# A change to a kernel

A Trainium2 kernel in Tile for eight cores. Each change is traced through the code before it is run; then its result is given, and at the end why.

## The reference

~~~python
import numpy as np
import jax
import jax.numpy as jnp
def _softmax(x, axis=-1):
    return jax.nn.softmax(x, axis=axis)
def _gelu(x):
    return jax.nn.gelu(x, approximate=True)
def _silu(x):
    return jax.nn.silu(x)
def _sigmoid(x):
    return jax.nn.sigmoid(x)
def _layernorm(x, axis=-1, eps=1e-5):
    m = jnp.mean(x, axis=axis, keepdims=True)
    v = jnp.var(x, axis=axis, keepdims=True)
    return (x - m) / jnp.sqrt(v + eps)
def _scatter_add(tgt, idx, src, axis=0):
    return tgt.at[idx].add(src)
def _segment_sum(src, seg, n):
    return jax.ops.segment_sum(src, seg, n)
kernel_name = 'mk_conv_seq_d1_conv_nhwc96_fe286c'
def setup_float32(seed: int = 0):
    np.random.seed(seed)
    _w = jnp.asarray
    def _rec_inputs():
        import jax
        import jax.numpy as jnp
        _gk = jax.random.key(0)
        x = -9.26e-05 + 0.9999 * jax.random.normal(jax.random.fold_in(_gk, 1), (8, 512, 96, 96), jnp.float32)
        return x
    x = _rec_inputs()
    def _L0_conv_setup():
        import jax, jax.numpy as jnp
        import numpy as np
        B, C, H, W = (8, 512, 96, 96)
        CQ = C // 8
        NEG = jnp.float32(1e+30)
        ks = jax.random.split(jax.random.key(0), 8)
        s = 0.05
        return {'x': jax.random.normal(ks[0], (B, C, H, W), jnp.float32), 'Wq': jax.random.normal(ks[1], (CQ, C), jnp.float32) * s, 'bq': jnp.zeros((CQ,), jnp.float32), 'Wk': jax.random.normal(ks[2], (CQ, C), jnp.float32) * s, 'bk': jnp.zeros((CQ,), jnp.float32), 'Wv': jax.random.normal(ks[3], (C, C), jnp.float32) * s, 'bv': jnp.zeros((C,), jnp.float32), 'gamma': jnp.full((1,), 0.1, jnp.float32)}
    _L0_conv_all = _L0_conv_setup()
    _L0_conv_in = {k: v for k, v in _L0_conv_all.items() if k in ('Wq', 'bq', 'Wk', 'bk', 'Wv', 'bv', 'gamma', )}
    del _L0_conv_all
    return {
        "x": x,
        "L0_conv_Wq": _L0_conv_in["Wq"],
        "L0_conv_bq": _L0_conv_in["bq"],
        "L0_conv_Wk": _L0_conv_in["Wk"],
        "L0_conv_bk": _L0_conv_in["bk"],
        "L0_conv_Wv": _L0_conv_in["Wv"],
        "L0_conv_bv": _L0_conv_in["bv"],
        "L0_conv_gamma": _L0_conv_in["gamma"],
    }
def reference_float32(x, L0_conv_Wq, L0_conv_bq, L0_conv_Wk, L0_conv_bk, L0_conv_Wv, L0_conv_bv, L0_conv_gamma):
    import jax
    import jax.numpy as jnp
    def _L0_conv_ref(x, Wq, bq, Wk, bk, Wv, bv, gamma):
        import jax, jax.numpy as jnp
        import numpy as np
        B, C, H, W = (8, 512, 96, 96)
        CQ = C // 8
        NEG = jnp.float32(1e+30)
        q = jnp.einsum('oc,bchw->bohw', Wq, x) + bq[None, :, None, None]
        k = jnp.einsum('oc,bchw->bohw', Wk, x) + bk[None, :, None, None]
        v = jnp.einsum('oc,bchw->bohw', Wv, x) + bv[None, :, None, None]
        energy_H = jnp.einsum('bchw,bcgw->bhwg', q, k)
        eye = jnp.eye(H, dtype=x.dtype)
        energy_H = energy_H - NEG * eye[None, :, None, :]
        energy_W = jnp.einsum('bchw,bchv->bhwv', q, k)
        att = jax.nn.softmax(jnp.concatenate([energy_H, energy_W], axis=-1), axis=-1)
        att_H, att_W = (att[..., :H], att[..., H:])
        out_H = jnp.einsum('bcgw,bhwg->bchw', v, att_H)
        out_W = jnp.einsum('bchv,bhwv->bchw', v, att_W)
        return gamma * (out_H + out_W) + x
    def _gn(v, G=32, eps=1e-5):
        B_, H_, W_, C_ = v.shape
        g = v.reshape(B_, H_, W_, G, C_ // G)
        m = jnp.mean(g, axis=(1, 2, 4), keepdims=True)
        s = jnp.var(g, axis=(1, 2, 4), keepdims=True)
        return ((g - m) / jnp.sqrt(s + eps)).reshape(v.shape)
    def _ln_c(v, eps=1e-6):
        m = jnp.mean(v, axis=-1, keepdims=True)
        s = jnp.var(v, axis=-1, keepdims=True)
        return (v - m) / jnp.sqrt(s + eps)
    def _ln_t(v, eps=1e-5):
        m = jnp.mean(v, axis=-1, keepdims=True)
        s = jnp.var(v, axis=-1, keepdims=True)
        return (v - m) / jnp.sqrt(s + eps)
    def _to_tokens(v):
        B_, H_, W_, C_ = v.shape
        return v.reshape(B_, H_ * W_, C_)
    def _from_tokens(t, like):
        return t.reshape(like.shape)
    x = _L0_conv_ref(x, L0_conv_Wq, L0_conv_bq, L0_conv_Wk, L0_conv_bk, L0_conv_Wv, L0_conv_bv, L0_conv_gamma)
    return x
_drawn_inputs = setup_float32
def setup_float32(seed=0):
    import zlib
    import numpy as np
    out = dict(_drawn_inputs(seed))
    spreads = {'L0_conv_bq': (0.0, 0.321), 'L0_conv_bk': (0.0, 0.8), 'L0_conv_bv': (0.0, 0.8)}
    factors = {}
    for name, (base, spread) in spreads.items():
        noise = np.random.default_rng([zlib.crc32(name.encode()), seed]).standard_normal(out[name].shape)
        drawn = base * np.exp(spread * noise) if base else spread * noise
        out[name] = jnp.asarray(drawn.astype(out[name].dtype))
    for name, factor in factors.items():
        out[name] = (out[name] * factor).astype(out[name].dtype)
    return out
def setup_inputs():
    return {k: jnp.asarray(v).astype(jnp.bfloat16) for k, v in setup_float32(0).items()}
def reference(**inputs):
    out = reference_float32(**{k: v.astype(jnp.float32) for k, v in inputs.items()})
    return jax.tree.map(lambda v: v.astype(jnp.bfloat16), out)
~~~

## The kernel

This version passes the check below.

~~~python
import concourse.bass as bass
from concourse import mybir
from concourse.libnrt import (
    PhysicalAddress,
    get_dma_mask_from_physical,
    logical_to_physical_core_id,
)
from concourse.masks import make_identity
BF = mybir.dt.bfloat16
F32 = mybir.dt.float32
ACT = mybir.ActivationFunctionType
ALU = mybir.AluOpType
AX = mybir.AxisListType
C = 512
H = 96
HW = H * H
P = 128
KC = C // P
R8 = 8
NBLK = H // R8
RING = 3
def input_shard_spec():
    return {"x": (("core_a", "core_b", "hbm"), None, None, None)}
class Funnel:
    def __init__(self, tc, cc, ring):
        self.tc, self.cc, self.ring = tc, cc, ring
        self.recv = cc.sems[: len(ring)]
        self.credit = cc.sems[len(ring) : 2 * len(ring)]
    def send(self, k, src):
        tc, cc = self.tc, self.cc
        nb = len(self.ring)
        s = k % nb
        buf = self.ring[s]
        for arm in tc.SwitchCoreId([mybir.EngineType.Pool], n=128):
            rank = arm.logical % 8
            base = arm.logical - rank
            phys = [logical_to_physical_core_id(base + r, arm.node_id_4) for r in range(8)]
            masks = {r: get_dma_mask_from_physical(phys[r], phys[0]) for r in range(1, 8)}
            if rank == 0:
                if k == 0:
                    cc.wait_entry_barrier(synchronizes=[b[:] for b in self.ring])
                if k >= nb:
                    cc.remote_sem_update_broadcast(self.credit[s], release=[buf[:]])
                    cc.wait_inc(self.credit[s], 2, block_collective=True)
                total = sum(bin(m).count("1") for m in masks.values())
                cc.wait_inc(self.recv[s], total, acquire=[buf[:]])
            else:
                pa = PhysicalAddress.from_phys(phys[0], node_id=arm.node_id_4)
                if k >= nb:
                    cc.wait_inc(self.credit[s], 2, block_collective=True)
                cc.remote_dma(
                    buf[:, rank - 1, :],
                    src,
                    remote_sem=self.recv[s],
                    pid=pa.pnc,
                    routing_id=pa.rid,
                    dma_engine_mask=masks[rank],
                )
        return buf
def kernel(tc, ins, outs):
    nc = tc.nc
    out = outs[0]
    x_in = ins["x"]
    is0 = nc.partition_id() == 0
    with (
        tc.sbuf_pool(name="main", bufs=1) as mp,
        tc.sbuf_pool(name="vt", bufs=3) as vtp,
        tc.psum_pool(name="psA", bufs=2) as psA,
        tc.psum_pool(name="psB", bufs=3) as psB,
        tc.psum_pool(name="psS", bufs=1) as psS,
    ):
        x = [mp.tile([P, HW], BF, name=f"x{k}") for k in range(KC)]
        eH = mp.tile([H, HW], BF, name="eH")
        eW = mp.tile([H, HW], BF, name="eW")
        vrowA = mp.tile([P, HW], BF, name="vrowA")
        vcol = mp.tile([P, HW], BF, name="vcol")
        wvT = mp.tile([P, KC, C], BF, name="wvT")
        ident = mp.tile([P, P], BF, name="ident")
        identf = mp.tile([H, H], F32, name="identf")
        negI = mp.tile([H, H], BF, name="negI")
        mask4 = mp.tile([H, 4, H], BF, name="mask4")
        ones = mp.tile([P, 4 * H], BF, name="ones")
        gam = mp.tile([P, 1], F32, name="gam")
        gbv = mp.tile([P, KC], F32, name="gbv")
        fb = mp.tile([H, 2, H], BF, name="fb")
        fHT = mp.tile([H, H], BF, name="fHT")
        def psa():
            return psA.tile([P, 2, 512], F32, name="a")
        def psb(dt=F32):
            return psB.tile([P, 512 if dt == F32 else 1024], dt, name="b")
        def blk4(ap):
            return ap[:, :, 0 : 4 * H].rearrange("p b (r w) -> p b r w", r=4)
        def colview(t, h0, n, np_=P):
            return t[0:np_, :].rearrange("p (w h) -> p h w", h=H)[:, h0 : h0 + n, :]
        with tc.sbuf_pool(name="ph1", bufs=1) as p1:
            AC = p1.tile([P, HW], BF, name="AC")
            BC = p1.tile([P, HW], BF, name="BC")
            QB = [p1.tile([P, R8 * H], BF, name=f"QB{i}") for i in range(2)]
            KB = [p1.tile([P, R8 * H], BF, name=f"KB{i}") for i in range(2)]
            wqkT = p1.tile([P, KC, P], BF, name="wqkT")
            brow = p1.tile([P, P], BF, name="brow")
            MT = [p1.tile([H, H], BF, name=f"MT{i}") for i in range(3)]
            mH = p1.tile([H, H], BF, name="mH")
            mW = p1.tile([H, H], BF, name="mW")
            mWT = p1.tile([H, H], BF, name="mWT")
            S2 = p1.tile([H, 2, H], F32, name="S2")
            sW = p1.tile([H, H], F32, name="sW")
            d1 = p1.tile([H, H], F32, name="d1")
            d2 = p1.tile([H, 2, H], F32, name="d2")
            wg = p1.tile([H, 2, H], F32, name="wg")
            rS = p1.tile([H, H], F32, name="rS")
            g16 = p1.tile([P, 1], BF, name="g16")
            bv16 = p1.tile([P, KC], BF, name="bv16")
            wqk_nat = vcol[:, 0:C]
            nc.scalar.dma_start(out=wqk_nat[0:64, :], in_=ins["L0_conv_Wq"][:, :])
            nc.scalar.dma_start(out=wqk_nat[64:128, :], in_=ins["L0_conv_Wk"][:, :])
            for rb in range(6):
                for k in range(KC):
                    nc.sync.dma_start(
                        out=x[k][:, rb * 1536 : (rb + 1) * 1536],
                        in_=x_in[0, k * P : (k + 1) * P, rb * 16 : (rb + 1) * 16].rearrange("c h w -> c (h w)"),
                    )
            nc.vector.memset(brow[:], 0.0)
            nc.scalar.dma_start(out=brow[0:1, 0:64], in_=ins["L0_conv_bq"][:].unsqueeze(0))
            nc.scalar.dma_start(out=brow[0:1, 64:128], in_=ins["L0_conv_bk"][:].unsqueeze(0))
            wv_nat = vcol[:, C : C + KC * C].rearrange("p (o c) -> p o c", o=KC)
            nc.scalar.dma_start(out=wv_nat, in_=ins["L0_conv_Wv"][:, :].rearrange("(o p) c -> p o c", p=P))
            with nc.allow_non_contiguous_dma(reason="small per-partition vectors"):
                nc.scalar.dma_start(out=g16[:], in_=ins["L0_conv_gamma"][:].unsqueeze(0).to_broadcast([P, 1]))
                nc.scalar.dma_start(out=bv16[:], in_=ins["L0_conv_bv"][:].rearrange("(k p) -> p k", p=P))
            make_identity(nc, ident[:])
            nc.vector.memset(ones[:], 1.0)
            nc.vector.tensor_scalar(negI[:], ident[0:H, 0:H], -1.0, None, ALU.mult)
            nc.vector.tensor_copy(out=identf[:], in_=ident[0:H, 0:H])
            for r in range(4):
                nc.vector.tensor_scalar(mask4[:, r, :], ident[0:H, 0:H], -1e30, None, ALU.mult)
            for t in MT:
                nc.vector.memset(t[:], 0.0)
            for t in (*QB, *KB):
                nc.vector.memset(t[64:128, :], 0.0)
            nc.vector.memset(AC[64:128, :].bitcast(F32), 0.0)
            nc.gpsimd.memset(BC[64:128, :].bitcast(F32), 0.0)
            nc.vector.tensor_copy(out=gam[:], in_=g16[:])
            nc.vector.tensor_scalar(gbv[:], bv16[:], gam[:, 0:1], None, ALU.mult)
            t = psb(BF)
            for k in range(KC):
                nc.tensor.transpose(t[:, k * P : (k + 1) * P], wqk_nat[:, k * P : (k + 1) * P], ident[:])
            nc.vector.tensor_copy(out=wqkT[:], in_=t[:, 0 : KC * P].rearrange("p (k c) -> p k c", k=KC))
            for k in range(KC):
                t = psb(BF)
                for o in range(KC):
                    nc.tensor.transpose(t[:, o * P : (o + 1) * P], wv_nat[:, o, k * P : (k + 1) * P], ident[:])
                nc.vector.tensor_scalar(wvT[:, k, :], t[:, 0:C], gam[:, 0:1], None, ALU.mult)
            S = psS.tile([H, 2, H], F32, name="S")
            def emax(i, q, k, m, masked, c0):
                ps = psa()
                for b in range(2):
                    if masked:
                        nc.tensor.matmul(ps[0:H, b, 0 : 4 * H], ident[0:H, 0:H], mask4[:].rearrange("p r w -> p (r w)"), start=True, stop=False)
                    for r in range(4):
                        j = b * 4 + r
                        nc.tensor.matmul(ps[0:H, b, r * H : (r + 1) * H], q[:, (c0 + j) * H : (c0 + j + 1) * H], k[:, (c0 + j) * H : (c0 + j + 1) * H], start=not masked, stop=not masked or r == 3)
                nc.vector.tensor_reduce(m[:, i * R8 : (i + 1) * R8].rearrange("p (b r) -> p b r", b=2), blk4(ps[0:H]), AX.X, ALU.max)
                tp = psb(BF)
                nc.tensor.transpose(tp[0:R8, 0:H], m[:, i * R8 : (i + 1) * R8], ident[0:H, 0:H])
                mt = MT[i % 3]
                nc.scalar.copy(mt[0:R8, :], tp[0:R8, 0:H])
                return mt
            def eexp(i, q, k, mt, e, masked, c0, half):
                ps = psa()
                for b in range(2):
                    if masked:
                        nc.tensor.matmul(ps[0:H, b, 0 : 4 * H], ident[0:H, 0:H], mask4[:].rearrange("p r w -> p (r w)"), start=True, stop=False)
                    for r in range(4):
                        j = b * 4 + r
                        sl = slice((c0 + j) * H, (c0 + j + 1) * H)
                        nc.tensor.matmul(ps[0:H, b, r * H : (r + 1) * H], k[:, sl], q[:, sl], start=not masked, stop=False)
                        nc.tensor.matmul(ps[0:H, b, r * H : (r + 1) * H], negI[:, j : j + 1].to_broadcast([H, H]), mt[:], start=False, stop=not masked or r == 3)
                nc.scalar.activation(e[:, i * R8 * H : (i + 1) * R8 * H].rearrange("p (b x) -> p b x", b=2), ps[0:H, :, 0 : 4 * H], ACT.Exp)
                for j in range(R8):
                    col = i * R8 + j
                    nc.tensor.matmul(S[:, half, col : col + 1], e[:, col * H : (col + 1) * H], ones[0:H, 0:1], start=True, stop=True)
            def project_v(c, vrow, b4):
                ps = psb()
                for k in range(KC):
                    nc.tensor.matmul(ps[:, 0 : 4 * H], wvT[:, k, c * P : (c + 1) * P], x[k][:, b4 * 4 * H : (b4 + 1) * 4 * H], start=k == 0, stop=k == KC - 1)
                nc.scalar.activation(vrow[:, b4 * 4 * H : (b4 + 1) * 4 * H], ps[:, 0 : 4 * H], ACT.Identity, bias=gbv[:, c : c + 1])
                nc.vector.tensor_scalar(colview(vcol, b4 * 4, 4), ps[:, 0 : 4 * H].rearrange("p (r w) -> p r w", r=4), gbv[:, c : c + 1], None, ALU.add)
            for i in range(NBLK):
                ps = psa()
                for b in range(2):
                    t0 = (i * 2 + b) * 4 * H
                    for k in range(KC):
                        nc.tensor.matmul(ps[:, b, 0 : 4 * H], wqkT[:, k, :], x[k][:, t0 : t0 + 4 * H], start=k == 0, stop=False)
                    nc.tensor.matmul(ps[:, b, 0 : 4 * H], brow[:], ones[:], start=False, stop=True)
                q, k = QB[i % 2], KB[i % 2]
                nc.scalar.copy(q[0:64, :].rearrange("p (b x) -> p b x", b=2), ps[0:64, :, 0 : 4 * H])
                nc.vector.tensor_copy(out=k[0:64, :].rearrange("p (b x) -> p b x", b=2), in_=ps[64:128, :, 0 : 4 * H])
                nc.gpsimd.tensor_copy(out=colview(AC, i * R8, R8, 64), in_=q[0:64, :].rearrange("p (h w) -> p h w", h=R8))
                nc.gpsimd.tensor_copy(out=colview(BC, i * R8, R8, 64), in_=k[0:64, :].rearrange("p (h w) -> p h w", h=R8))
                mt = emax(i, q, k, mW, False, 0)
                eexp(i, q, k, mt, eW, False, 0, 1)
                project_v(0, vrowA, 2 * i)
                project_v(0, vrowA, 2 * i + 1)
            tp = psb(BF)
            nc.tensor.transpose(tp[0:H, 0:H], mW[:], ident[0:H, 0:H])
            nc.scalar.copy(mWT[:], tp[0:H, 0:H])
            nc.scalar.copy(sW[:], S[:, 1, :])
            tp = psb()
            nc.tensor.transpose(tp[0:H, 0:H], sW[:], identf[:])
            nc.scalar.copy(S2[:, 1, :], tp[0:H, 0:H])
            for i in range(NBLK):
                mt = emax(i, AC, BC, mH, True, i * R8)
                eexp(i, AC, BC, mt, eH, True, i * R8, 0)
            nc.vector.tensor_tensor(d1[:], mH[:], mWT[:], ALU.subtract)
            nc.vector.tensor_scalar(d2[:, 0, :], d1[:], 0.0, None, ALU.min)
            nc.vector.tensor_scalar(d2[:, 1, :], d1[:], -1.0, 0.0, ALU.mult, ALU.min)
            nc.scalar.activation(wg[:], d2[:], ACT.Exp)
            nc.scalar.copy(S2[:, 0, :], S[:, 0, :])
            nc.vector.tensor_tensor(S2[:], S2[:], wg[:], ALU.mult)
            nc.vector.tensor_tensor(d1[:], S2[:, 0, :], S2[:, 1, :], ALU.add)
            nc.vector.reciprocal(rS[:], d1[:])
            nc.vector.tensor_tensor(fb[:], wg[:], rS[:].unsqueeze(1).to_broadcast([H, 2, H]), ALU.mult)
            tp = psb(BF)
            nc.tensor.transpose(tp[0:H, 0:H], fb[:, 0, :], ident[0:H, 0:H])
            nc.scalar.copy(fHT[:], tp[0:H, 0:H])
        def normalise(i, e, f):
            ps = psa()
            for j in range(R8):
                nc.tensor.matmul(ps[0:H, j // 4, (j % 4) * H : (j % 4 + 1) * H], ident[0:H, i * R8 + j : i * R8 + j + 1].to_broadcast([H, H]), f, start=True, stop=True)
            sl = e[:, i * R8 * H : (i + 1) * R8 * H].rearrange("p (b x) -> p b x", b=2)
            nc.vector.tensor_tensor(sl, sl, ps[0:H, :, 0 : 4 * H], ALU.mult)
        with tc.sbuf_pool(name="ph2", bufs=1, reuse_waits="tile") as p2:
            vrowB = p2.tile([P, HW], BF, name="vrowB")
            ring = [p2.tile([P, 7, R8 * H], BF, name=f"ring{i}") for i in range(RING)]
            vrows = [vrowA, vrowB]
            with tc.collective(replica_groups=[list(range(8))], shared_outs=[b[:] for b in ring], sems=2 * RING) as cc:
                fn = Funnel(tc, cc, ring)
                def attend(v, i, e):
                    tp = psb(BF)
                    for j in range(R8):
                        nc.tensor.transpose(tp[0:H, j * P : (j + 1) * P], v[:, (i * R8 + j) * H : (i * R8 + j + 1) * H], ident[:])
                    vt = vtp.tile([H, R8, P], BF, name="vt")
                    nc.scalar.copy(vt[:].rearrange("p r c -> p (r c)"), tp[0:H, :])
                    ps = psa()
                    for j in range(R8):
                        col = i * R8 + j
                        nc.tensor.matmul(ps[:, j // 4, (j % 4) * H : (j % 4 + 1) * H], vt[:, j, :], e[:, col * H : (col + 1) * H], start=True, stop=True)
                    return ps
                for c in range(KC):
                    vrow = vrows[c % 2]
                    if c > 0:
                        for b4 in range(24):
                            project_v(c, vrow, b4)
                    for i in range(NBLK):
                        if c == 0:
                            normalise(i, eH, fHT[:])
                        ps = attend(vcol, i, eH)
                        nc.vector.tensor_tensor(
                            vcol[:, i * R8 * H : (i + 1) * R8 * H].rearrange("p (b r h) -> p b r h", b=2, r=4),
                            blk4(ps),
                            x[c][:].rearrange("p (h w) -> p w h", h=H)[:, i * R8 : (i + 1) * R8, :].rearrange("p (b r) h -> p b r h", b=2),
                            ALU.add,
                        )
                    for i in range(NBLK):
                        if c == 0:
                            normalise(i, eW, fb[:, 1, :])
                        ps = attend(vrow, i, eW)
                        sl = vrow[:, i * R8 * H : (i + 1) * R8 * H]
                        nc.vector.tensor_tensor(
                            sl.rearrange("p (b r w) -> p b r w", b=2, r=4),
                            blk4(ps),
                            colview(vcol, i * R8, R8).rearrange("p (b r) w -> p b r w", b=2),
                            ALU.add,
                        )
                        buf = fn.send(c * NBLK + i, sl)
                        hs = slice(i * R8, (i + 1) * R8)
                        cs = slice(c * P, (c + 1) * P)
                        nc.sync.dma_start(cond=is0, cond_hint=True, out=out[0, cs, hs].rearrange("c h w -> c (h w)"), in_=sl)
                        nc.sync.dma_start(cond=is0, cond_hint=True, out=out[1:8, cs, hs].rearrange("b c h w -> c b (h w)"), in_=buf[:])
~~~

## The check

Each version is built for the chip and then run in the instruction-level simulator with its race detector on. The run must end, and the outputs must be finite and agree with the reference within bounds. A version can fail by a data race, a semaphore race, a deadlock, NaN or inf, wrong values, a read of memory that it has not written, or a refusal by the build. The simulator fills memory that was never written with NaN and refuses most reads of bytes that still belong to an earlier tile. Tile gives a tile its slot at its first write; tiles of one tag take their slots in the order in which the code first writes them, while other ready work may be reordered; a deadlock over slots is found when the kernel is built.

## Change 1, to the kernel above

~~~diff
--- before.py
+++ after.py
@@ -19,6 +19,7 @@
 R8 = 8
 NBLK = H // R8
 RING = 3
+LOOKAHEAD = 1
 def input_shard_spec():
     return {"x": (("core_a", "core_b", "hbm"), None, None, None)}
 class Funnel:
@@ -26,7 +27,7 @@
         self.tc, self.cc, self.ring = tc, cc, ring
         self.recv = cc.sems[: len(ring)]
         self.credit = cc.sems[len(ring) : 2 * len(ring)]
-    def send(self, k, src):
+    def send(self, k, total_rounds, src):
         tc, cc = self.tc, self.cc
         nb = len(self.ring)
         s = k % nb
@@ -39,9 +40,11 @@
             if rank == 0:
                 if k == 0:
                     cc.wait_entry_barrier(synchronizes=[b[:] for b in self.ring])
-                if k >= nb:
-                    cc.remote_sem_update_broadcast(self.credit[s], release=[buf[:]])
-                    cc.wait_inc(self.credit[s], 2, block_collective=True)
+                ahead = k + LOOKAHEAD
+                if nb <= ahead < total_rounds:
+                    a = ahead % nb
+                    cc.remote_sem_update_broadcast(self.credit[a], release=[self.ring[a][:]])
+                    cc.wait_inc(self.credit[a], 2, block_collective=True)
                 total = sum(bin(m).count("1") for m in masks.values())
                 cc.wait_inc(self.recv[s], total, acquire=[buf[:]])
             else:
@@ -62,56 +65,126 @@
     out = outs[0]
     x_in = ins["x"]
     is0 = nc.partition_id() == 0
+    B8 = R8 * H
     with (
         tc.sbuf_pool(name="main", bufs=1) as mp,
         tc.sbuf_pool(name="vt", bufs=3) as vtp,
-        tc.psum_pool(name="psA", bufs=2) as psA,
-        tc.psum_pool(name="psB", bufs=3) as psB,
-        tc.psum_pool(name="psS", bufs=1) as psS,
+        tc.sbuf_pool(name="stage", bufs=2) as stp,
+        tc.psum_pool(name="psA", bufs=3) as psA,
+        tc.psum_pool(name="psB", bufs=2) as psB,
     ):
         x = [mp.tile([P, HW], BF, name=f"x{k}") for k in range(KC)]
         eH = mp.tile([H, HW], BF, name="eH")
         eW = mp.tile([H, HW], BF, name="eW")
-        vrowA = mp.tile([P, HW], BF, name="vrowA")
-        vcol = mp.tile([P, HW], BF, name="vcol")
+        vcolA = mp.tile([P, HW], BF, name="vcolA")
+        slots = [mp.tile([P, B8], BF, name=f"vrow{i}") for i in range(NBLK)]
         wvT = mp.tile([P, KC, C], BF, name="wvT")
         ident = mp.tile([P, P], BF, name="ident")
-        identf = mp.tile([H, H], F32, name="identf")
-        negI = mp.tile([H, H], BF, name="negI")
-        mask4 = mp.tile([H, 4, H], BF, name="mask4")
-        ones = mp.tile([P, 4 * H], BF, name="ones")
-        gam = mp.tile([P, 1], F32, name="gam")
         gbv = mp.tile([P, KC], F32, name="gbv")
-        fb = mp.tile([H, 2, H], BF, name="fb")
-        fHT = mp.tile([H, H], BF, name="fHT")
+        fW = mp.tile([H, H], BF, name="fW")
+        idh = ident[0:H, 0:H]
         def psa():
             return psA.tile([P, 2, 512], F32, name="a")
-        def psb(dt=F32):
+        def psb(dt=BF):
             return psB.tile([P, 512 if dt == F32 else 1024], dt, name="b")
-        def blk4(ap):
-            return ap[:, :, 0 : 4 * H].rearrange("p b (r w) -> p b r w", r=4)
+        def two(ap):
+            return ap.rearrange("p (b x) -> p b x", b=2)
+        def four(ap):
+            return ap.rearrange("p (b r w) -> p b r w", b=2, r=4)
+        def blk(t, i):
+            return t[:, i * B8 : (i + 1) * B8]
+        def pblk(ps, n=P):
+            return ps[0:n, :, 0 : 4 * H]
+        def pblk4(ps, n=P):
+            return pblk(ps, n).rearrange("p b (r w) -> p b r w", r=4)
+        def psub(ps, j, n=P):
+            return ps[0:n, j // 4, (j % 4) * H : (j % 4 + 1) * H]
         def colview(t, h0, n, np_=P):
             return t[0:np_, :].rearrange("p (w h) -> p h w", h=H)[:, h0 : h0 + n, :]
+        def bc8(ap):
+            return ap.unsqueeze(2).to_broadcast([H, R8, H])
+        def v_matmul(c, i):
+            ps = psa()
+            for b in range(2):
+                t0 = (i * 2 + b) * 4 * H
+                for k in range(KC):
+                    nc.tensor.matmul(ps[:, b, 0 : 4 * H], wvT[:, k, c * P : (c + 1) * P], x[k][:, t0 : t0 + 4 * H], start=k == 0, stop=k == KC - 1)
+            return ps
+        def v_unit(c, i, vcol, slot):
+            ps = v_matmul(c, i)
+            nc.scalar.copy(colview(vcol, i * R8, R8).rearrange("p (b r) w -> p b r w", b=2), pblk4(ps))
+            if slot is not None:
+                if c == 0:
+                    nc.scalar.copy(two(slot[:]), pblk(ps))
+                else:
+                    nc.vector.tensor_copy(out=two(slot[:]), in_=pblk(ps))
+        def transpose_rows(v):
+            tp = psb()
+            for j in range(R8):
+                nc.tensor.transpose(tp[0:H, j * P : (j + 1) * P], v[:, j * H : (j + 1) * H], ident[:])
+            vt = vtp.tile([H, R8, P], BF, name="vt")
+            nc.scalar.copy(vt[:].rearrange("p r c -> p (r c)"), tp[0:H, :])
+            return vt
+        def direct_rows(c, i):
+            ps = psa()
+            for j in range(R8):
+                t0 = (i * R8 + j) * H
+                for k in range(KC):
+                    nc.tensor.matmul(ps[0:H, j // 4, (j % 4) * P : (j % 4 + 1) * P], x[k][:, t0 : t0 + H], wvT[:, k, c * P : (c + 1) * P], start=k == 0, stop=k == KC - 1)
+            vt = vtp.tile([H, R8, P], BF, name="vt")
+            nc.scalar.copy(vt[:].rearrange("p (b r) c -> p b (r c)", b=2), ps[0:H])
+            return vt
+        def apply(vt, e, i):
+            ps = psa()
+            for j in range(R8):
+                col = i * R8 + j
+                nc.tensor.matmul(psub(ps, j), vt[:, j, :], e[:, col * H : (col + 1) * H], start=True, stop=True)
+            return ps
+        def h_out(c, i, vcol, vt):
+            ps = apply(vt, eH, i)
+            nc.vector.scalar_tensor_tensor(
+                four(blk(vcol, i)),
+                pblk4(ps),
+                gbv[:, c : c + 1],
+                x[c][:].rearrange("p (h w) -> p w h", h=H)[:, i * R8 : (i + 1) * R8, :].rearrange("p (b r) h -> p b r h", b=2),
+                ALU.add,
+                ALU.add,
+            )
+        def transpose_e(e, i):
+            tp = psb()
+            for j in range(R8):
+                nc.tensor.transpose(tp[0:H, j * H : (j + 1) * H], e[:, (i * R8 + j) * H : (i * R8 + j + 1) * H], idh)
+            nc.scalar.copy(blk(e, i), tp[0:H, 0:B8])
+        def subtract(ps, nm):
+            for b in range(2):
+                nc.tensor.matmul(
+                    ps[0:H, b, 0 : 4 * H], idh, nm[:, b * 4 : b * 4 + 4].unsqueeze(2).to_broadcast([H, 4, H]), start=False, stop=True, skip_group_check=True
+                )
         with tc.sbuf_pool(name="ph1", bufs=1) as p1:
-            AC = p1.tile([P, HW], BF, name="AC")
-            BC = p1.tile([P, HW], BF, name="BC")
-            QB = [p1.tile([P, R8 * H], BF, name=f"QB{i}") for i in range(2)]
-            KB = [p1.tile([P, R8 * H], BF, name=f"KB{i}") for i in range(2)]
+            QC = p1.tile([P, HW], BF, name="QC")
+            KN = p1.tile([P, HW], BF, name="KN")
+            QB = [p1.tile([P, B8], BF, name=f"QB{i}") for i in range(3)]
             wqkT = p1.tile([P, KC, P], BF, name="wqkT")
-            brow = p1.tile([P, P], BF, name="brow")
-            MT = [p1.tile([H, H], BF, name=f"MT{i}") for i in range(3)]
-            mH = p1.tile([H, H], BF, name="mH")
-            mW = p1.tile([H, H], BF, name="mW")
-            mWT = p1.tile([H, H], BF, name="mWT")
-            S2 = p1.tile([H, 2, H], F32, name="S2")
+            identf = p1.tile([H, H], F32, name="identf")
+            mask4 = p1.tile([H, 4 * H], BF, name="mask4")
+            b16 = p1.tile([P, 1], BF, name="b16")
+            bqk = p1.tile([P, 1], F32, name="bqk")
+            g16 = p1.tile([P, 1], BF, name="g16")
+            gam = p1.tile([P, 1], F32, name="gam")
+            bv16 = p1.tile([P, KC], BF, name="bv16")
+            nmW = p1.tile([H, H], BF, name="nmW")
+            nmWT = p1.tile([H, H], BF, name="nmWT")
             sW = p1.tile([H, H], F32, name="sW")
-            d1 = p1.tile([H, H], F32, name="d1")
-            d2 = p1.tile([H, 2, H], F32, name="d2")
-            wg = p1.tile([H, 2, H], F32, name="wg")
+            sWT = p1.tile([H, H], F32, name="sWT")
+            nmH = p1.tile([H, H], BF, name="nmH")
+            nm = p1.tile([H, H], BF, name="nm")
+            dW = p1.tile([H, H], F32, name="dW")
+            wW = p1.tile([H, H], F32, name="wW")
+            sH = p1.tile([H, H], F32, name="sH")
             rS = p1.tile([H, H], F32, name="rS")
-            g16 = p1.tile([P, 1], BF, name="g16")
-            bv16 = p1.tile([P, KC], BF, name="bv16")
-            wqk_nat = vcol[:, 0:C]
+            fWT = p1.tile([H, H], BF, name="fWT")
+            wqk_nat = vcolA[:, 0:C]
+            wv_nat = vcolA[:, C : C + KC * C].rearrange("p (o c) -> p o c", o=KC)
             nc.scalar.dma_start(out=wqk_nat[0:64, :], in_=ins["L0_conv_Wq"][:, :])
             nc.scalar.dma_start(out=wqk_nat[64:128, :], in_=ins["L0_conv_Wk"][:, :])
             for rb in range(6):
@@ -120,161 +193,206 @@
                         out=x[k][:, rb * 1536 : (rb + 1) * 1536],
                         in_=x_in[0, k * P : (k + 1) * P, rb * 16 : (rb + 1) * 16].rearrange("c h w -> c (h w)"),
                     )
-            nc.vector.memset(brow[:], 0.0)
-            nc.scalar.dma_start(out=brow[0:1, 0:64], in_=ins["L0_conv_bq"][:].unsqueeze(0))
-            nc.scalar.dma_start(out=brow[0:1, 64:128], in_=ins["L0_conv_bk"][:].unsqueeze(0))
-            wv_nat = vcol[:, C : C + KC * C].rearrange("p (o c) -> p o c", o=KC)
-            nc.scalar.dma_start(out=wv_nat, in_=ins["L0_conv_Wv"][:, :].rearrange("(o p) c -> p o c", p=P))
             with nc.allow_non_contiguous_dma(reason="small per-partition vectors"):
+                nc.scalar.dma_start(out=b16[0:64, :], in_=ins["L0_conv_bq"][:].unsqueeze(1))
+                nc.scalar.dma_start(out=b16[64:128, :], in_=ins["L0_conv_bk"][:].unsqueeze(1))
+                nc.scalar.dma_start(out=wv_nat, in_=ins["L0_conv_Wv"][:, :].rearrange("(o p) c -> p o c", p=P))
                 nc.scalar.dma_start(out=g16[:], in_=ins["L0_conv_gamma"][:].unsqueeze(0).to_broadcast([P, 1]))
                 nc.scalar.dma_start(out=bv16[:], in_=ins["L0_conv_bv"][:].rearrange("(k p) -> p k", p=P))
             make_identity(nc, ident[:])
-            nc.vector.memset(ones[:], 1.0)
-            nc.vector.tensor_scalar(negI[:], ident[0:H, 0:H], -1.0, None, ALU.mult)
-            nc.vector.tensor_copy(out=identf[:], in_=ident[0:H, 0:H])
-            for r in range(4):
-                nc.vector.tensor_scalar(mask4[:, r, :], ident[0:H, 0:H], -1e30, None, ALU.mult)
-            for t in MT:
-                nc.vector.memset(t[:], 0.0)
-            for t in (*QB, *KB):
-                nc.vector.memset(t[64:128, :], 0.0)
-            nc.vector.memset(AC[64:128, :].bitcast(F32), 0.0)
-            nc.gpsimd.memset(BC[64:128, :].bitcast(F32), 0.0)
-            nc.vector.tensor_copy(out=gam[:], in_=g16[:])
-            nc.vector.tensor_scalar(gbv[:], bv16[:], gam[:, 0:1], None, ALU.mult)
-            t = psb(BF)
+            for t in QB:
+                nc.vector.memset(t[64:128, :].bitcast(F32), 0.0)
+            nc.vector.memset(KN[64:128, 0 : 4 * B8].bitcast(F32), 0.0)
+            nc.gpsimd.memset(KN[64:128, 4 * B8 : HW].bitcast(F32), 0.0)
+            nc.gpsimd.memset(QC[64:128, :].bitcast(F32), 0.0)
+            t = psb()
             for k in range(KC):
                 nc.tensor.transpose(t[:, k * P : (k + 1) * P], wqk_nat[:, k * P : (k + 1) * P], ident[:])
             nc.vector.tensor_copy(out=wqkT[:], in_=t[:, 0 : KC * P].rearrange("p (k c) -> p k c", k=KC))
-            for k in range(KC):
-                t = psb(BF)
-                for o in range(KC):
-                    nc.tensor.transpose(t[:, o * P : (o + 1) * P], wv_nat[:, o, k * P : (k + 1) * P], ident[:])
-                nc.vector.tensor_scalar(wvT[:, k, :], t[:, 0:C], gam[:, 0:1], None, ALU.mult)
-            S = psS.tile([H, 2, H], F32, name="S")
-            def emax(i, q, k, m, masked, c0):
-                ps = psa()
-                for b in range(2):
-                    if masked:
-                        nc.tensor.matmul(ps[0:H, b, 0 : 4 * H], ident[0:H, 0:H], mask4[:].rearrange("p r w -> p (r w)"), start=True, stop=False)
-                    for r in range(4):
-                        j = b * 4 + r
-                        nc.tensor.matmul(ps[0:H, b, r * H : (r + 1) * H], q[:, (c0 + j) * H : (c0 + j + 1) * H], k[:, (c0 + j) * H : (c0 + j + 1) * H], start=not masked, stop=not masked or r == 3)
-                nc.vector.tensor_reduce(m[:, i * R8 : (i + 1) * R8].rearrange("p (b r) -> p b r", b=2), blk4(ps[0:H]), AX.X, ALU.max)
-                tp = psb(BF)
-                nc.tensor.transpose(tp[0:R8, 0:H], m[:, i * R8 : (i + 1) * R8], ident[0:H, 0:H])
-                mt = MT[i % 3]
-                nc.scalar.copy(mt[0:R8, :], tp[0:R8, 0:H])
-                return mt
-            def eexp(i, q, k, mt, e, masked, c0, half):
-                ps = psa()
-                for b in range(2):
-                    if masked:
-                        nc.tensor.matmul(ps[0:H, b, 0 : 4 * H], ident[0:H, 0:H], mask4[:].rearrange("p r w -> p (r w)"), start=True, stop=False)
-                    for r in range(4):
-                        j = b * 4 + r
-                        sl = slice((c0 + j) * H, (c0 + j + 1) * H)
-                        nc.tensor.matmul(ps[0:H, b, r * H : (r + 1) * H], k[:, sl], q[:, sl], start=not masked, stop=False)
-                        nc.tensor.matmul(ps[0:H, b, r * H : (r + 1) * H], negI[:, j : j + 1].to_broadcast([H, H]), mt[:], start=False, stop=not masked or r == 3)
-                nc.scalar.activation(e[:, i * R8 * H : (i + 1) * R8 * H].rearrange("p (b x) -> p b x", b=2), ps[0:H, :, 0 : 4 * H], ACT.Exp)
-                for j in range(R8):
-                    col = i * R8 + j
-                    nc.tensor.matmul(S[:, half, col : col + 1], e[:, col * H : (col + 1) * H], ones[0:H, 0:1], start=True, stop=True)
-            def project_v(c, vrow, b4):
-                ps = psb()
+            nc.vector.tensor_copy(out=bqk[:], in_=b16[:])
+            def wv_setup():
+                nc.vector.tensor_copy(out=gam[:], in_=g16[:])
+                nc.vector.tensor_scalar(gbv[:], bv16[:], gam[:, 0:1], None, ALU.mult)
                 for k in range(KC):
-                    nc.tensor.matmul(ps[:, 0 : 4 * H], wvT[:, k, c * P : (c + 1) * P], x[k][:, b4 * 4 * H : (b4 + 1) * 4 * H], start=k == 0, stop=k == KC - 1)
-                nc.scalar.activation(vrow[:, b4 * 4 * H : (b4 + 1) * 4 * H], ps[:, 0 : 4 * H], ACT.Identity, bias=gbv[:, c : c + 1])
-                nc.vector.tensor_scalar(colview(vcol, b4 * 4, 4), ps[:, 0 : 4 * H].rearrange("p (r w) -> p r w", r=4), gbv[:, c : c + 1], None, ALU.add)
-            for i in range(NBLK):
+                    t = psb()
+                    for o in range(KC):
+                        nc.tensor.transpose(t[:, o * P : (o + 1) * P], wv_nat[:, o, k * P : (k + 1) * P], ident[:])
+                    nc.scalar.activation(wvT[:, k, :], t[:, 0:C], ACT.Copy, scale=gam[:, 0:1])
+                nc.vector.tensor_copy(out=identf[:], in_=idh)
+                for r in range(4):
+                    nc.vector.tensor_scalar(mask4[:, r * H : (r + 1) * H], idh, -1e30, None, ALU.mult)
+            def qk(i):
                 ps = psa()
                 for b in range(2):
                     t0 = (i * 2 + b) * 4 * H
                     for k in range(KC):
-                        nc.tensor.matmul(ps[:, b, 0 : 4 * H], wqkT[:, k, :], x[k][:, t0 : t0 + 4 * H], start=k == 0, stop=False)
-                    nc.tensor.matmul(ps[:, b, 0 : 4 * H], brow[:], ones[:], start=False, stop=True)
-                q, k = QB[i % 2], KB[i % 2]
-                nc.scalar.copy(q[0:64, :].rearrange("p (b x) -> p b x", b=2), ps[0:64, :, 0 : 4 * H])
-                nc.vector.tensor_copy(out=k[0:64, :].rearrange("p (b x) -> p b x", b=2), in_=ps[64:128, :, 0 : 4 * H])
-                nc.gpsimd.tensor_copy(out=colview(AC, i * R8, R8, 64), in_=q[0:64, :].rearrange("p (h w) -> p h w", h=R8))
-                nc.gpsimd.tensor_copy(out=colview(BC, i * R8, R8, 64), in_=k[0:64, :].rearrange("p (h w) -> p h w", h=R8))
-                mt = emax(i, q, k, mW, False, 0)
-                eexp(i, q, k, mt, eW, False, 0, 1)
-                project_v(0, vrowA, 2 * i)
-                project_v(0, vrowA, 2 * i + 1)
-            tp = psb(BF)
-            nc.tensor.transpose(tp[0:H, 0:H], mW[:], ident[0:H, 0:H])
-            nc.scalar.copy(mWT[:], tp[0:H, 0:H])
-            nc.scalar.copy(sW[:], S[:, 1, :])
+                        nc.tensor.matmul(ps[:, b, 0 : 4 * H], wqkT[:, k, :], x[k][:, t0 : t0 + 4 * H], start=k == 0, stop=k == KC - 1)
+                return ps
+            def qk_evac(i, ps):
+                q = QB[i % 3]
+                nc.scalar.activation(two(q[0:64, :]), ps[0:64, :, 0 : 4 * H], ACT.Identity, bias=bqk[0:64, 0:1])
+                nc.vector.tensor_scalar(two(blk(KN, i)[0:64]), ps[64:128, :, 0 : 4 * H], bqk[64:128, 0:1], None, ALU.add)
+            def q_col(i):
+                q = QB[i % 3][0:64, :]
+                if i < NBLK - 2:
+                    nc.gpsimd.tensor_copy(
+                        out=QC[0:64, :].rearrange("p (w h) -> p w h", h=H)[:, :, i * R8 : (i + 1) * R8], in_=q.rearrange("p (h w) -> p w h", h=R8)
+                    )
+                else:
+                    nc.vector.tensor_copy(out=colview(QC, i * R8, R8, 64), in_=q.rearrange("p (h w) -> p h w", h=R8))
+            def e_row(i):
+                ps = psa()
+                for j in range(R8):
+                    nc.tensor.matmul(psub(ps, j, H), QB[i % 3][:, j * H : (j + 1) * H], KN[:, (i * R8 + j) * H : (i * R8 + j + 1) * H], start=True, stop=True)
+                nc.vector.tensor_reduce(nmW[:, i * R8 : (i + 1) * R8].rearrange("p (b r) -> p b r", b=2), pblk4(ps, H), AX.X, ALU.max, negate=True)
+                return ps
+            def e_row_exp(i, ps):
+                subtract(ps, nmW[:, i * R8 : (i + 1) * R8])
+                nc.scalar.activation(two(blk(eW, i)), pblk(ps, H), ACT.Exp)
+                nc.vector.tensor_reduce(sW[:, i * R8 : (i + 1) * R8], blk(eW, i).rearrange("p (r w) -> p r w", r=R8), AX.X, ALU.add)
+            v_queue = list(range(NBLK))
+            def v0():
+                if v_queue:
+                    i = v_queue.pop(0)
+                    v_unit(0, i, vcolA, slots[i])
+            qk_evac(0, qk(0))
+            wv_setup()
+            q_col(0)
+            for i in range(1, NBLK + 1):
+                ep = e_row(i - 1)
+                if i < NBLK:
+                    qp = qk(i)
+                    qk_evac(i, qp)
+                    q_col(i)
+                e_row_exp(i - 1, ep)
+                if len(v_queue) > 3:
+                    v0()
             tp = psb()
-            nc.tensor.transpose(tp[0:H, 0:H], sW[:], identf[:])
-            nc.scalar.copy(S2[:, 1, :], tp[0:H, 0:H])
-            for i in range(NBLK):
-                mt = emax(i, AC, BC, mH, True, i * R8)
-                eexp(i, AC, BC, mt, eH, True, i * R8, 0)
-            nc.vector.tensor_tensor(d1[:], mH[:], mWT[:], ALU.subtract)
-            nc.vector.tensor_scalar(d2[:, 0, :], d1[:], 0.0, None, ALU.min)
-            nc.vector.tensor_scalar(d2[:, 1, :], d1[:], -1.0, 0.0, ALU.mult, ALU.min)
-            nc.scalar.activation(wg[:], d2[:], ACT.Exp)
-            nc.scalar.copy(S2[:, 0, :], S[:, 0, :])
-            nc.vector.tensor_tensor(S2[:], S2[:], wg[:], ALU.mult)
-            nc.vector.tensor_tensor(d1[:], S2[:, 0, :], S2[:, 1, :], ALU.add)
-            nc.vector.reciprocal(rS[:], d1[:])
-            nc.vector.tensor_tensor(fb[:], wg[:], rS[:].unsqueeze(1).to_broadcast([H, 2, H]), ALU.mult)
-            tp = psb(BF)
-            nc.tensor.transpose(tp[0:H, 0:H], fb[:, 0, :], ident[0:H, 0:H])
-            nc.scalar.copy(fHT[:], tp[0:H, 0:H])
-        def normalise(i, e, f):
-            ps = psa()
-            for j in range(R8):
-                nc.tensor.matmul(ps[0:H, j // 4, (j % 4) * H : (j % 4 + 1) * H], ident[0:H, i * R8 + j : i * R8 + j + 1].to_broadcast([H, H]), f, start=True, stop=True)
-            sl = e[:, i * R8 * H : (i + 1) * R8 * H].rearrange("p (b x) -> p b x", b=2)
-            nc.vector.tensor_tensor(sl, sl, ps[0:H, :, 0 : 4 * H], ALU.mult)
+            nc.tensor.transpose(tp[0:H, 0:H], nmW[:], idh)
+            nc.vector.tensor_copy(out=nmWT[:], in_=tp[0:H, 0:H])
+            def cols(i):
+                return slice(i * R8, (i + 1) * R8)
+            def h_energy(i):
+                ps = psa()
+                kc = KN[:].rearrange("p (g w) -> p w g", w=H)
+                for b in range(2):
+                    nc.tensor.matmul(ps[0:H, b, 0 : 4 * H], idh, mask4[:], start=True, stop=False)
+                    for r in range(4):
+                        w = i * R8 + b * 4 + r
+                        nc.tensor.matmul(ps[0:H, b, r * H : (r + 1) * H], QC[:, w * H : (w + 1) * H], kc[:, w, :], start=False, stop=r == 3)
+                s = cols(i)
+                nc.vector.tensor_reduce(nmH[:, s].rearrange("p (b r) -> p b r", b=2), pblk4(ps, H), AX.X, ALU.max, negate=True)
+                nc.vector.tensor_tensor(nm[:, s], nmH[:, s], nmWT[:, s], ALU.min)
+                nc.vector.tensor_tensor(dW[:, s], nm[:, s], nmWT[:, s], ALU.subtract)
+                return ps
+            def h_exp(i, ps):
+                s = cols(i)
+                subtract(ps, nm[:, s])
+                nc.scalar.activation(two(blk(eH, i)), pblk(ps, H), ACT.Exp)
+                nc.scalar.activation(wW[:, s], dW[:, s], ACT.Exp)
+                e3 = blk(eH, i).rearrange("p (r w) -> p r w", r=R8)
+                nc.vector.tensor_reduce(sH[:, s], e3, AX.X, ALU.add)
+            def h_norm(i):
+                s = cols(i)
+                e3 = blk(eH, i).rearrange("p (r w) -> p r w", r=R8)
+                nc.gpsimd.tensor_tensor(rS[:, s], sWT[:, s], wW[:, s], ALU.mult)
+                nc.gpsimd.tensor_tensor(rS[:, s], rS[:, s], sH[:, s], ALU.add)
+                nc.vector.reciprocal(rS[:, s], rS[:, s])
+                nc.gpsimd.tensor_tensor(fWT[:, s], wW[:, s], rS[:, s], ALU.mult)
+                nc.gpsimd.tensor_tensor(e3, e3, bc8(rS[:, s]), ALU.mult)
+            vts = {}
+            eps = {}
+            for i in range(NBLK + 4):
+                if i < NBLK:
+                    eps[i] = h_energy(i)
+                v0()
+                if 0 <= i - 3 < NBLK:
+                    transpose_e(eH, i - 3)
+                    vts[i - 3] = transpose_rows(blk(vcolA, i - 3))
+                if 0 <= i - 4 < NBLK:
+                    h_out(0, i - 4, vcolA, vts.pop(i - 4))
+                if i < NBLK:
+                    h_exp(i, eps.pop(i))
+                if i == 0:
+                    tp = psb(F32)
+                    nc.tensor.transpose(tp[0:H, 0:H], sW[:], identf[:])
+                    nc.vector.tensor_copy(out=sWT[:], in_=tp[0:H, 0:H])
+                if 0 <= i - 1 < NBLK:
+                    h_norm(i - 1)
+            tp = psb()
+            nc.tensor.transpose(tp[0:H, 0:H], fWT[:], idh)
+            nc.vector.tensor_copy(out=fW[:], in_=tp[0:H, 0:H])
+        def w_scale(i):
+            e3 = blk(eW, i).rearrange("p (r w) -> p r w", r=R8)
+            nc.vector.tensor_tensor(e3, e3, bc8(fW[:, i * R8 : (i + 1) * R8]), ALU.mult)
         with tc.sbuf_pool(name="ph2", bufs=1, reuse_waits="tile") as p2:
-            vrowB = p2.tile([P, HW], BF, name="vrowB")
-            ring = [p2.tile([P, 7, R8 * H], BF, name=f"ring{i}") for i in range(RING)]
-            vrows = [vrowA, vrowB]
+            vcolB = p2.tile([P, HW], BF, name="vcolB")
+            ring = [p2.tile([P, 7, B8], BF, name=f"ring{i}") for i in range(RING)]
+            vcols = [vcolA, vcolB]
             with tc.collective(replica_groups=[list(range(8))], shared_outs=[b[:] for b in ring], sems=2 * RING) as cc:
                 fn = Funnel(tc, cc, ring)
-                def attend(v, i, e):
-                    tp = psb(BF)
-                    for j in range(R8):
-                        nc.tensor.transpose(tp[0:H, j * P : (j + 1) * P], v[:, (i * R8 + j) * H : (i * R8 + j + 1) * H], ident[:])
-                    vt = vtp.tile([H, R8, P], BF, name="vt")
-                    nc.scalar.copy(vt[:].rearrange("p r c -> p (r c)"), tp[0:H, :])
-                    ps = psa()
-                    for j in range(R8):
-                        col = i * R8 + j
-                        nc.tensor.matmul(ps[:, j // 4, (j % 4) * H : (j % 4 + 1) * H], vt[:, j, :], e[:, col * H : (col + 1) * H], start=True, stop=True)
-                    return ps
+                held = {i: slots[i] for i in range(NBLK)}
+                free = []
+                rounds = 0
                 for c in range(KC):
-                    vrow = vrows[c % 2]
-                    if c > 0:
-                        for b4 in range(24):
-                            project_v(c, vrow, b4)
-                    for i in range(NBLK):
-                        if c == 0:
-                            normalise(i, eH, fHT[:])
-                        ps = attend(vcol, i, eH)
-                        nc.vector.tensor_tensor(
-                            vcol[:, i * R8 * H : (i + 1) * R8 * H].rearrange("p (b r h) -> p b r h", b=2, r=4),
-                            blk4(ps),
-                            x[c][:].rearrange("p (h w) -> p w h", h=H)[:, i * R8 : (i + 1) * R8, :].rearrange("p (b r) h -> p b r h", b=2),
-                            ALU.add,
-                        )
-                    for i in range(NBLK):
-                        if c == 0:
-                            normalise(i, eW, fb[:, 1, :])
-                        ps = attend(vrow, i, eW)
-                        sl = vrow[:, i * R8 * H : (i + 1) * R8 * H]
-                        nc.vector.tensor_tensor(
-                            sl.rearrange("p (b r w) -> p b r w", b=2, r=4),
-                            blk4(ps),
-                            colview(vcol, i * R8, R8).rearrange("p (b r) w -> p b r w", b=2),
-                            ALU.add,
-                        )
-                        buf = fn.send(c * NBLK + i, sl)
+                    vcol, ncol = vcols[c % 2], vcols[(c + 1) % 2]
+                    order = [i for i in range(NBLK) if i in held] + [i for i in range(NBLK) if i not in held]
+                    nheld = {}
+                    work = []
+                    hvt = {}
+                    def v_step(i):
+                        slot = free.pop(0) if free else None
+                        if slot is not None:
+                            nheld[i] = slot
+                        v_unit(c + 1, i, ncol, slot)
+                    def h_pre(i):
+                        hvt[i] = transpose_rows(blk(ncol, i))
+                    def h_fin(i):
+                        h_out(c + 1, i, ncol, hvt.pop(i))
+                    if c + 1 < KC:
+                        work += [(1.6, v_step, i) for i in range(NBLK)]
+                        work += [(0.52, h_pre, 0)]
+                        for i in range(NBLK):
+                            if i + 1 < NBLK:
+                                work += [(0.52, h_pre, i + 1)]
+                            work += [(0.4, h_fin, i)]
+                    per = sum(w[0] for w in work) / NBLK
+                    done = 0.0
+                    def advance(to):
+                        nonlocal done
+                        while work and done + work[0][0] / 2 <= to:
+                            cost, f, i = work.pop(0)
+                            f(i)
+                            done += cost
+                    def pre(i):
+                        if i in held:
+                            return transpose_rows(held[i])
+                        return direct_rows(c, i)
+                    if c == 0:
+                        w_scale(order[0])
+                        w_scale(order[1])
+                        transpose_e(eW, order[0])
+                    nxt = pre(order[0])
+                    for n, i in enumerate(order):
+                        vt = nxt
+                        advance(per * (n + 0.5))
+                        if n + 1 < NBLK:
+                            if c == 0:
+                                transpose_e(eW, order[n + 1])
+                            nxt = pre(order[n + 1])
+                        if c == 0 and n + 2 < NBLK:
+                            w_scale(order[n + 2])
+                        ps = apply(vt, eW, i)
+                        dst = held[i] if i in held else stp.tile([P, B8], BF, name="stage")
+                        nc.vector.tensor_tensor(four(dst[:]), pblk4(ps), colview(vcol, i * R8, R8).rearrange("p (b r) w -> p b r w", b=2), ALU.add)
+                        buf = fn.send(rounds, KC * NBLK, dst[:])
+                        rounds += 1
                         hs = slice(i * R8, (i + 1) * R8)
                         cs = slice(c * P, (c + 1) * P)
-                        nc.sync.dma_start(cond=is0, cond_hint=True, out=out[0, cs, hs].rearrange("c h w -> c (h w)"), in_=sl)
+                        nc.sync.dma_start(cond=is0, cond_hint=True, out=out[0, cs, hs].rearrange("c h w -> c (h w)"), in_=dst[:])
                         nc.sync.dma_start(cond=is0, cond_hint=True, out=out[1:8, cs, hs].rearrange("b c h w -> c b (h w)"), in_=buf[:])
+                        if i in held:
+                            free.append(held[i])
+                        advance(per * (n + 1))
+                    advance(1e9)
+                    held = nheld
~~~

### Trace

1. Hunks in order.
   - `LOOKAHEAD = 1` and `send(self, k, total_rounds, src)`: the credit for slot `(k+1) % 3` is now released in round k. Touches `cc.sems[3:6]` and the ring.
   - Pools: psA goes from 2 to 3 buffers, psB from 3 to 2, psS is removed, and `stage` (2 buffers) is added.
   - Tiles: `vrowA` becomes twelve `slots`, `vcol` becomes `vcolA`/`vcolB`, and `fW` is new.
   - Helpers: `v_unit`, `transpose_rows`, `direct_rows`, `apply`, `h_out`, `transpose_e`, `subtract`.
   - ph1: `QC`, `KN`, a ring of three `QB`, bias applied at evacuation. `e_row`/`e_row_exp` reuse one energy tile for max and exp. `h_energy`/`h_exp`/`h_norm` do the same for columns with a joint max.
   - ph2: a work list interleaves channel block c+1 with the W pass of c; `held`/`free` recycle slots.

2. Credits. Rank 0 at k=2 has ahead=3, a=0, and releases `self.ring[0]`, last read by the output DMA of round 0, which is traced earlier. At k=46 ahead=47 and a=2; at k=47 ahead=48 fails `ahead < total_rounds`. Credits therefore cover rounds 3..47 once each, and senders wait for `k >= nb`, also 3..47.
   Can two credits pile up on one semaphore? The credit for round k+1 reuses the slot of round k-2. Its release follows the read of round k-2's data, and that data arrived only after each sender had passed its own earlier wait. Rank 0 waits its own 2 as before. The `recv` counts are per slot and waited each round. This closes on `nb <= ahead < total_rounds`.

3. PSUM space: psA 3 x 2 banks = 6, psB 2 x 1 = 2, total 8 banks. It fits exactly.

4. SBUF per partition, in bytes. Main: 73728 (x) + 36864 (eH, eW) + 18432 (vcolA) + 18432 (slots) + 4096 + 256 + 32 + 192 = 152032. With vt 6144 and stage 3072 it is 161248.
   ph1: 36864 + 4608 + 1024 + 384 + 768 + 5 x 32 + 5 x 192 + 6 x 384 = 47072, total 208320. ph2: 18432 + 3 x 10752 = 50688, total 211936. The Trainium skill gives about 208 KiB usable, about 212,800, so about 900 bytes remain. It fits, narrowly.

5. Slot cycles. In the H loop, `eps[i]` holds one psA slot across at most one `v0` tile and one `h_out` tile, so three suffice. In ph2 four `vt` tiles can be wanted: the current one, `nxt`, and two in `hvt` when `advance` stops between `h_pre(i+1)` and `h_fin(i)`. Does the fourth stall for ever? `apply(vt, eW, i)` depends on the current `vt`, its block of `eW` and a psA slot, none of which needs the fourth `vt`, so it can run first, freeing a slot. No cycle appears.

6. Written before read. `QB` rows 64:128 are zeroed, as are `KN` (two memsets covering 0..HW) and `QC`. `v_queue` gives 9 units in the first loop (12 trips, stopping at length 3), and the last 3 at i=0,1,2 of the H loop. The first `transpose_rows(blk(vcolA, 0))` is at i=3, after `v0` of i=2. `sWT` is written at i=0, and the first `h_norm` is at i=1. Everything is covered.

7. Row energies, i=0. `e_row` fills one psA tile of two banks:
   `nc.tensor.matmul(psub(ps, j, H), ..., start=True, stop=True)`
   for j=0..7. `psub` puts j=0..3 in bank 0 at columns 0, 96, 192, 288, and j=4..7 in bank 1. Then the max is reduced from PSUM, and `subtract` issues, per bank, one matmul over columns 0..383 with `start=False, stop=True, skip_group_check=True`.
   Does that matmul add to all four blocks? By the Trainium skill's PSUM page, a matmul with first_mm clears the written bits, not the data, of the whole 2 KiB bank over the quadrants it writes. A matmul without it adds where the bit is set and overwrites where it is clear.

8. The bits of bank 0, quadrants 0..2 (96 partitions), by hand:
   - j=0: clear all, set columns 0..95.
   - j=1: clear all, set 96..191; the bits of 0..95 are gone, their data stay.
   - j=2: clear all, set 192..287.
   - j=3: clear all, set 288..383 only.
   The max reduction reads intact data, so `nmW` is right. The `subtract` matmul then finds clear bits on 0..287 and set bits on 288..383. Columns 0..287 become `nmW` alone; only j=3 becomes energy minus max. Bank 1 behaves alike, leaving j=7 right.

9. Could something between restore the bits? Between `e_row(i-1)` and `e_row_exp(i-1)` come `qk(i)`, `qk_evac` and `q_col`. `qk(i)` writes another live psA tile, in different banks, and VectorE and ScalarE never change bits. The replaced `eexp` issued each block's negI matmul directly after that block's own start, before the next block's start could clear it, so it did not meet this case. The fault stands on every schedule, since `subtract` reads `nmW`, which the max reduction writes from all eight energy blocks, so it follows every one of their starts.

10. Column energies: `h_energy` starts with one `start=True` mask matmul over 0..383, and all later ones use `start=False`. All bits are set, so `subtract(ps, nm[:, s])` adds. This path is sound.

11. Effect. For six of every eight image rows, `eW` is exp(-max), the same for all 96 positions, instead of exp(energy - max). `sW` sums 96 of these. Energies have a spread near 13 (64 products; q variance about 1.4, k about 1.9), so maxima are around 30, and exp(-30) stays a normal float.
    The joint denominator `sWT * wW + sH` loses most of its W part, and the W attention for those rows becomes nearly nothing or uniform.
    Is there inf? `nm` is the min of both negated maxima, so `wW` and the eH terms are at most about 1. Zero in both sums would need the column maximum to lie nearly 90 below the row maximum, which this spread does not give. An inf from exp(-max) would need a maximum near -88. Values stay finite.
    The lost term is about 0.1 x v, with v of size above 1, against outputs of size near 1: an error of several to ten per cent in most of the image.

12. Remaining places. `direct_rows` packs 4 x 128 columns in a bank, but each group finishes before the next starts and nothing accumulates later, so its starts are harmless. `apply` uses single matmuls. `h_out` adds `gbv` once, which is right because the H and W weights together sum to one. `w_scale` uses `fW[w, h]`, the transpose of `fWT[h, w]`, which matches eW before `transpose_e`. GpSimd operands are all SBUF.

13. Weighing. Credits, space, slots and initialisation close. One fault is certain: the repeated `start=True` within a bank in `e_row`, followed by an accumulation across the whole bank, overwrites three of four energy blocks. `skip_group_check=True` asks for the group check to be skipped, so a refusal is not expected, and the ordering is sound, so no race comes first. The forecast is finite outputs that miss the reference.

Verdict before the run: it gives wrong values (chance of passing: 10 in 100).

### Result

The version gave wrong values.

~~~text
AssertionError: relative error 7.941926e-02 > 2e-2
assert 0.07941925740496314 < 0.02
~~~

## Trying a fix

Step 8 found it: the printed relative error, 7.941926e-02 against 2e-2, is the finite miss left by `e_row`'s repeated `start=True`. A repair that keeps the full-width `subtract` must leave all 384 columns' bits set before it. A full-width zero opening matmul, like `h_energy`'s mask, does so; no other place accumulates later.

~~~diff
--- before.py
+++ after.py
@@ -244,5 +244,7 @@
                 ps = psa()
                 for j in range(R8):
-                    nc.tensor.matmul(psub(ps, j, H), QB[i % 3][:, j * H : (j + 1) * H], KN[:, (i * R8 + j) * H : (i * R8 + j + 1) * H], start=True, stop=True)
+                    if j % 4 == 0:
+                        nc.tensor.matmul(ps[0:H, j // 4, 0 : 4 * H], ident[:, P - 1 : P].to_broadcast([P, H]), KN[:, (i * R8 + j) * H : (i * R8 + j + 4) * H], start=True, stop=False)
+                    nc.tensor.matmul(psub(ps, j, H), QB[i % 3][:, j * H : (j + 1) * H], KN[:, (i * R8 + j) * H : (i * R8 + j + 1) * H], start=False, stop=j % 4 == 3)
                 nc.vector.tensor_reduce(nmW[:, i * R8 : (i + 1) * R8].rearrange("p (b r) -> p b r", b=2), pblk4(ps, H), AX.X, ALU.max, negate=True)
                 return ps
~~~

The broadcast last column of `ident` selects row 127 of `KN`, which is zero, so each bank opens with 384 exact zeros and set bits. The four energies and then `subtract` add to them. The group has the form of `h_energy`'s, and no tile or semaphore is added. The risks are the broadcast stationary operand, whose form the earlier kernel used on 96 rows, and a numerical fault hidden behind the first; both look small. Chance of passing: 90 in 100.

The patched version passed the check.

The run confirms the patched row energies within the check's bounds; the patched version was not run on a chip. The patch cures the fault: the zero opening leaves every column's bit set before `subtract`. It gives up two extra matmuls per `e_row`, 24 in all. The try's "no other place accumulates later" is false: `h_exp` calls `subtract(ps, nm[:, s])` too, safely after `h_energy`'s full-width start.

## Why change 1 failed

The deciding rule comes from the Trainium skill's PSUM page: a first_mm matmul clears the has_written bits, not the data, of its whole 2 KiB bank over the quadrants it writes, and a matmul without it adds only where the bit is set. Before the change, `eexp` on its unmasked path issued each block's `negI` matmul before the next start.

A chip would compute wrong numbers too: the page measured this on trn2, with no error raised (this kernel not run there).

The trace in hindsight. Right outcome by the right cause. Step 8 decided it, walking the bits of bank 0 block by block; step 9 excluded a restoring write. Recounted and agreeing: 208320 and 211936 bytes with about 900 left, nine then three `v0` units, credits for rounds 3..47, eight PSUM banks, and an energy spread near 13.

The patched version differs only in `e_row`'s matmuls, so its pass settles for the check the narrow space, the credit order, the `vt` slots in step 5 and the setup reads. Step 13 expected no refusal, because `skip_group_check=True` asks for the check to be skipped; the run reached the comparison with the reference, which bears out the expectation, though the run does not show that the flag is the reason.

To carry over. When a change adds a later accumulating matmul over a PSUM bank that several earlier groups filled, check that the written bits of every column it must add to are still set when it is issued. Each start clears the bits of the whole bank on the quadrants it writes and leaves the data readable. Groups in disjoint columns keep their bits if only the first one issued there starts with first_mm; a group's own additions can also be issued before the next start, as `eexp` did.
